# Two graph-attention layers, each followed by a mixture-of-experts feed-forward stage

A Trainium2 kernel in raw Bass, and a series of changes to it. Each change is traced through the code, then its result is given.

The kernel keeps all 2,048 node rows in `x`, works in `C` = 4 chunks of `CT` = 4 tiles, and writes one instruction stream per engine inside one block. PE fills the eight PSUM banks with transposes, projections, attention sums and expert layers; ACT copies most of them out; DVE normalises, builds masks and gates; Pool adds results into `x`; SP and Pool issue the loads. The first layer is followed by eight experts with a top-two gate, the second by experts routed per group of 32 rows. Every order between engines is a hand-counted semaphore: PE's `use` waits until a bank's last content was copied out, and ACT's `got` counts the fills of a bank. The same SBUF and PSUM space serves several phases, so the counts also say when bytes may be reused.

## The inputs

The reference program's inputs, by name, type and shape:

~~~text
x: float32 [2048, 128]
adj: int32 [2048, 2048]
L0_gnn_W: float32 [128, 128]
L0_gnn_b: float32 [128]
L0_gnn_a: float32 [4, 64]
L0_ffn_Wg: float32 [8, 128]
L0_ffn_bg: float32 [8]
L0_ffn_W1: float32 [8, 512, 128]
L0_ffn_b1: float32 [8, 512]
L0_ffn_W2: float32 [8, 128, 512]
L0_ffn_b2: float32 [8, 128]
L1_gnn_W: float32 [128, 128]
L1_gnn_a: float32 [64, 1]
L1_ffn_route_id: int32 [64]
L1_ffn_Wi: float32 [256, 128]
L1_ffn_bi: float32 [256]
L1_ffn_Wr: float32 [2, 16, 256, 256]
L1_ffn_br: float32 [2, 16, 256]
L1_ffn_Ws: float32 [2, 1, 256, 256]
L1_ffn_bs: float32 [2, 1, 256]
L1_ffn_Wo: float32 [128, 256]
L1_ffn_bo: float32 [128]
~~~

## The kernel

This version passes the check below. Parts that the changes do not touch are left out, as marked.

~~~python
from contextlib import ExitStack
import numpy as np
import concourse.bass as bass
from concourse import mybir
ALU = mybir.AluOpType
ACT = mybir.ActivationFunctionType
F32 = mybir.dt.float32
BF16 = mybir.dt.bfloat16
I32 = mybir.dt.int32
AX_X = mybir.AxisListType.X
RMAX = bass.bass_isa.ReduceOp.max
P = 128
N = 2048
T = N // P
CT = 4
C = T // CT
CW = CT * P
H = 4
DH = P // H
V1 = DH + 1
PARTS = 3
VW = PARTS * V1
QT = 4
Q = T // QT
E0 = 8
HC = 4
E1 = 16
HID = 256
KC = HID // P
L = 2
GRP = 32
GT = P // GRP
EPS = 1e-5
SLOPE = 0.2
BIG = 2.0 ** 40
SHIFT = 60.0
LIFT = 15.0
NEG = -3.0e38
XC = P + 2 * H
XM = XC + 1
class Count:
    def __init__(self):
        self.n, self.off, self.bank = {}, {}, {}
    def event(self, name, by=1):
        self.n[name] = self.n.get(name, 0) + by
        return self.at(name)
    def at(self, name):
        return self.off.get(name, 0) + self.n.get(name, 0)
    def fill(self, b, name):
        self.event(name)
        self.bank[b] = (name, self.n[name])
    def freed(self, b):
        name, n = self.bank[b]
        return name, self.off.get(name, 0) + n
    def enter(self, i, first, per):
        self.at_entry = dict(self.n), dict(self.off), dict(self.bank)
        for name, by in per.items():
            self.off[name] = (i - first) * by + self.off.get(name, 0)
    def leave(self, turns, per):
        n0, off0, bank0 = self.at_entry
        made = {name: n - n0.get(name, 0) for name, n in self.n.items() if n != n0.get(name, 0)}
        assert made == per, (made, per)
        for b, (name, n) in self.bank.items():
            assert bank0.get(b) in ((name, n), (name, n - per.get(name, 0))), (b, name)
        for name, by in per.items():
            self.off[name] = (turns - 1) * by + off0.get(name, 0)
def gnn_moe_stack(nc, a, out):
    with ExitStack() as ctx:
        def sb(name, shape, dt=F32):
            return ctx.enter_context(nc.sbuf_tensor(name, shape, dt))
        def sem(name):
            return ctx.enter_context(nc.semaphore(name))
# ... lines 73 to 94 left out
        def in_arena(parts, *dims):
            n = int(np.prod(dims))
            at[0] += n
            return arena[0:parts, at[0] - n:at[0]]
# ... lines 99 to 158 left out
        sc2 = sb("sc2", [P, CT, E0])
        first_i = sb("first_i", [P, E0], I32)
        first_w = sb("first_w", [P, E0])
        oh = sb("oh", [P, 2, CT, E0])
        key = sb("key", [P, CT, E0])
        gst = sb("gst", [P, 8, CT])
        comb = sb("comb", [P, CT, E0])
        routing = sb("routing", [P, CW])
        combT = routing[0:E0, :].rearrange("e (t i) -> e t i", t=CT)
        ohx = routing[:, 0:CW // 2].bitcast(BF16)
        route = sb("route", [1, N // GRP], I32)
        route16 = sb("route16", [P, N // GRP], I32)
        routef = sb("routef", [P, N // GRP])
        chan_i = sb("chan_i", [P, 1], I32)
        chan = sb("chan", [P, 1])
        above_g = sb("above_g", [P, P // GRP - 1])
        onehot = sb("onehot", [P, N // GRP])
        bank = [ctx.enter_context(nc.psum_tensor(f"bank{b}", [P, 512], F32)) for b in range(8)]
        bankb = [t[:, :].bitcast(BF16) for t in bank]
        full = [sem(f"bank{b}_full") for b in range(8)]
        s_x = [sem(f"x_chunk{c}_loaded") for c in range(C)]
        s_w = sem("first_projection_loaded")
        s_w2 = sem("small_weights_loaded")
        s_wp = [sem(f"expert_pair_slot{r}_loaded") for r in range(2)]
        s_w1 = sem("second_mixture_loaded")
        s_adj = [sem(f"adj_slot{r}_loaded") for r in range(4)]
        s_sel = [sem(f"selected_weights_slot{r}_loaded") for r in range(2 * L * GT)]
        s_const = sem("constants_ready")
        s_pool = sem("gpsimd_step_done")
        s_dve = sem("vector_step_done")
        s_brep = sem("bias_replicated")
# ... lines 190 to 222 left out
        NW = 4 + 2 * H + 2
        NW2 = 6 + 2 * PARTS
        NW1 = 5
        NC = 8
        ROWS = (range(6, 8), range(8, 10), range(10, 13), range(13, T))
        HB = (2, 3, 6, 7)
        BANK3 = 2 * C + C * E0
        BANK5 = C * (E0 // 2 + 1)
        FFN_Y = C * (E0 + 1)
        block = ctx.enter_context(nc.Block())
        def more(ap, n):
            return ap.unsqueeze(len(ap.shape)).to_broadcast([*ap.shape, n])
        def split(engine, h, then):
# ... lines 236 to 243 left out
            if h:
                engine.wait_ge(s_u, h)
            engine.tensor_tensor(u6[:, :, h, :, 2, :], f, u6[:, :, h, :, 1, :], ALU.subtract).then_inc(s_u, 1)
        @block.sync
        def _(sp):
# ... lines 249 to 262 left out
            sp.dma_start(brow, a["gb0"].to_broadcast([P, P])).then_inc(s_w, 16)
            sp.dma_start(wgT[:, :], a["wgT"]).then_inc(s_w2, 16)
            sp.dma_start(bg[:, :], a["bg"]).then_inc(s_w2, 16)
            sp.dma_start(b1[:, :, :], a["b1"]).then_inc(s_w2, 16)
            sp.dma_start(b2[:, :], a["b2"]).then_inc(s_w2, 16)
            sp.dma_start(route[:, :], a["route"]).then_inc(s_w2, 16)
            sp.dma_start(route16[:, :], a["route"].to_broadcast([P, N // GRP])).then_inc(s_w2, 16)
            for g in range(PARTS):
                rows = slice(g * GRP, g * GRP + E1)
                sp.dma_start(brs[rows, :], a["br"]).then_inc(s_w2, 16)
                sp.dma_start(bsr[rows, :], a["bs"].to_broadcast([E1, L * HID])).then_inc(s_w2, 16)
            sp.wait_ge(s_u, H)
            sp.wait_ge(s_arg, 2)
            def load_pair(c, h, wait):
                if wait:
                    sp.wait_ge(full[5], c * (H + 1) + (h if h >= 2 else h - 1))
                e = slice(2 * h, 2 * h + 2)
                sp.dma_start(w1[:, h % 2, :, :], a["w1T"][:, e, :]).then_inc(s_wp[h % 2], 16)
                sp.dma_start(w2[:, h % 2, :, :, :], a["w2T"][:, e, :, :]).then_inc(s_wp[h % 2], 16)
# ... lines 282 to 292 left out
            def select(pair, wait):
                for r in range(2):
                    for l in range(L):
                        for g in range(GT):
                            s = (r * L + l) * GT + g
                            e = sp.value_load(route[0:1, bass.ds(pair * 2 * GT + r * GT + g, 1)], min_val=0,
                                              max_val=E1 - 1)
                            if wait:
                                sp.wait_ge(full[3 + 2 * r],
# ... lines 302 to 312 left out
        def _(pool):
            nc.gpsimd.memset(ident[:, :], 0.0).then_inc(s_pool, 1)
            for m in (asel[0], asel[1]):
                nc.gpsimd.memset(m[:, :], 0.0).then_inc(s_const, 1)
            nc.gpsimd.memset(ones[:, :], 1.0).then_inc(s_const, 1)
            for i, v in enumerate((SHIFT, SLOPE * SHIFT, -SHIFT, -SLOPE * SHIFT)):
                last = nc.gpsimd.memset(consts[:, i:i + 1], v)
            last.then_inc(s_const, 1)
            nc.gpsimd.iota(first_i[:, :], pattern=[[-1, E0]], base=E0, channel_multiplier=0).then_inc(s_pool, 1)
            nc.gpsimd.iota(chan_i[:, :], pattern=[[0, 1]], base=0, channel_multiplier=1).then_inc(s_pool, 1)
            pool.wait_ge(s_pool, 3)
            nc.gpsimd.affine_select(out=ident[:, :], in_=ident[:, :], compare_op=ALU.not_equal, fill=1.0,
                                    base=0, pattern=[[-1, P]], channel_multiplier=1).then_inc(s_pool, 1)
            nc.gpsimd.tensor_copy(first_w[:, :], first_i[:, :]).then_inc(s_const, 1)
            nc.gpsimd.tensor_copy(chan[:, :], chan_i[:, :]).then_inc(s_const, 1)
            pool.wait_ge(s_pool, 4)
            nc.gpsimd.tensor_copy(identb[:, :], ident[:, :]).then_inc(s_const, 1)
            nc.gpsimd.memset(ysb[:, 0:2, :], 0.0)
            nc.gpsimd.memset(pmax[:, :], 0.0).then_inc(s_const, 1)
            def load_rows(r):
                if r >= 4:
                    pool.wait_ge(full[7], r - 3 + (0 if r < 8 else 2 if r < 12 else 3))
                pool.dma_start(adj[:, r % 4, :], a["adj"][r * P:(r + 1) * P, :]).then_inc(s_adj[r % 4], 16)
            for r in range(8):
                load_rows(r)
            pool.wait_ge(s_w, 16 * NW)
            for c in range(C):
                pool.wait_ge(s_xn, c + 1)
                xi = x[:, c * CT:(c + 1) * CT, :]
                nc.gpsimd.tensor_tensor(xi, xi, brow.unsqueeze(1).to_broadcast([P, CT, P]),
                                        ALU.add).then_inc(s_xb, 1)
            pool.wait_ge(s_pm, 1)
            nc.gpsimd.partition_all_reduce(gmax[:, :], pmax[:, :], P, RMAX).then_inc(s_gm, 1)
            pool.wait_ge(s_exp, 1)
            k = Count()
            def then(ins):
                ins.then_inc(s_split, 1)
                pool.wait_ge(s_split, k.event("split"))
            for h in range(1, H):
                split(nc.gpsimd, h, then)
                for r in {1: range(8, 10), 2: range(10, 12), 3: range(12, T)}[h]:
                    load_rows(r)
            pool.wait_ge(s_w2, 16 * NW2)
            then(nc.gpsimd.tensor_tensor(brs, brs, bsr, ALU.add))
            for g in range(1, P // GRP):
                then(nc.gpsimd.tensor_scalar(above_g[:, g - 1:g], chan[:, 0:1], float(g * GRP), -1.0, ALU.is_ge,
                                             ALU.mult))
            for g in range(1, PARTS):
                then(nc.gpsimd.tensor_copy(bpart, brs))
                then(nc.gpsimd.tensor_scalar(bpart, bpart, above_g[:, g - 1:g], None, ALU.mult))
                then(nc.gpsimd.tensor_tensor(brs, brs, bpart, ALU.add))
            nc.gpsimd.tensor_copy(bparts[:, :, :].rearrange("e l n -> e (l n)"), brs).then_inc(s_wc, 1)
            then(nc.gpsimd.tensor_scalar(above_g[:, :], above_g[:, :], float(GRP), None, ALU.mult))
            for g in range(1, P // GRP):
                then(nc.gpsimd.tensor_tensor(chan[:, :], chan[:, :], above_g[:, g - 1:g], ALU.add))
            for n in range(FFN_Y):
                c, e = divmod(n, E0 + 1)
                pool.wait_ge(ev["y"], n + 1)
                if e:
                    pool.wait_ge(s_acc, n)
                xi = x[:, c * CT:(c + 1) * CT, :]
                nc.gpsimd.tensor_tensor(xi, xi, ysb[:, e % 3, :].rearrange("p (t d) -> p t d", d=P),
                                        ALU.add).then_inc(s_acc, 1)
                if c == C - 1 and e in (2, 3, 5, E0):
                    g = (2, 3, 5, E0).index(e)
                    tiles = slice(g * CT, (g + 1) * CT)
                    pool.wait_ge(s_exp, 3 + g)
                    nc.gpsimd.tensor_tensor(v1[:, tiles, 0:P], whx1[:, tiles, 0:P],
                                            v1[:, tiles, P:P + 1].to_broadcast([P, CT, P]),
                                            ALU.mult).then_inc(s_u, 1)
            nc.gpsimd.tensor_copy(routef[:, :], route16[:, :]).then_inc(s_pool, 1)
            pool.wait_ge(s_pool, 5)
            nc.gpsimd.tensor_scalar(onehot[:, :], routef[:, :], chan[:, 0:1], None,
                                    ALU.is_equal).then_inc(s_pool, 1)
            pool.wait_ge(s_w1, 16 * NW1)
            for l in range(L):
                for kc in range(KC):
                    d = ws[:, l, kc * HID + kc * P:kc * HID + (kc + 1) * P]
                    nc.gpsimd.tensor_tensor(d, d, ident[:, :], ALU.add).then_inc(s_wc, 1)
            pool.wait_ge(s_pool, 6)
            outv = out.rearrange("(t p) d -> p t d", p=P)
            for c in range(C):
                nc.gpsimd.tensor_copy(ohx.rearrange("e (g i) -> e g i", i=GRP),
                                      more(onehot[:, c * CT * GT:(c + 1) * CT * GT], GRP)).then_inc(s_ohx, 1)
                pool.wait_ge(s_xn, 3 * C + c + 1)
                xi = x[:, c * CT:(c + 1) * CT, :]
                nc.gpsimd.tensor_tensor(xi, xi, bo.unsqueeze(1).to_broadcast([P, CT, P]),
                                        ALU.add).then_inc(s_xb, 1)
                pool.wait_ge(s_xb, C + c + 1)
                for i in range(CT):
                    pool.wait_ge(ev["y"], FFN_Y + c * CT + i + 1)
                    xi = x[:, c * CT + i, :]
                    nc.gpsimd.tensor_tensor(xi, xi, ysb[:, 0, i * P:(i + 1) * P], ALU.add).then_inc(s_acc, 1)
                pool.wait_ge(s_acc, FFN_Y + c * CT + CT)
                pool.dma_start(outv[:, c * CT:(c + 1) * CT, :],
                               x[:, c * CT:(c + 1) * CT, :]).then_inc(s_out, 16)
            pool.wait_ge(s_out, 16 * C)
        @block.tensor
        def _(pe):
            k = Count()
            mm = nc.tensor.matmul
            def use(b, event):
                if b in k.bank:
                    name, v = k.freed(b)
                    pe.wait_ge(ev[name], v)
                k.fill(b, event)
            def ln_transpose(b=6, src=xn):
                pe.wait_ge(s_xn, k.event("xn"))
                use(b, "hTc")
                for i in range(CT):
                    last = nc.tensor.transpose(bank[b][:, i * P:(i + 1) * P], src[:, i, :], ident[:, :])
                last.then_inc(full[b], 1)
            def normalised():
                pe.wait_ge(ev["hTc"], k.at("hTc"))
            def mask_rows(r):
                pe.wait_ge(s_adj[r % 4], 16 * (r // 4 + 1))
                for half in range(2):
                    b = 6 + half
                    use(b, "mask")
                    for j in range(T // 2):
                        jt = half * T // 2 + j
                        last = nc.tensor.transpose(bankb[b][:, j * P:(j + 1) * P],
                                                   adj[:, r % 4, jt * P:(jt + 1) * P], identb[:, :])
                    last.then_inc(full[b], 1)
            def project(s, c):
                pe.wait_ge(ev["hTc"], s * 2 * C + c + 1)
                for i in range(CT):
                    b = 2 + i // 2
                    if i % 2 == 0:
                        use(b, "proj")
                    t = c * CT + i
                    last = mm(bank[b][:, (i % 2) * XM:(i % 2) * XM + XC + s], hT[:, t * P:(t + 1) * P],
                              wxs[s][:, 0:XC + s], start=True, stop=True)
                    if i % 2:
                        last.then_inc(full[b], 1)
            def source_row(h, c):
                b = 6 + h % 2
                use(b, "rows")
                mm(bank[b][:, :], wrep[:, h, :], hT[:, bass.ts(c, CW)], start=True,
                   stop=True).then_inc(full[b], 1)
            def attend(h):
                use(0, "att")
                use(1, "att")
                for q in range(Q):
                    pe.wait_ge(s_ind, k.event("ind"))
                    for j in range(QT):
                        t = q * QT + j
# ... lines 460 to 470 left out
            def scores():
                ln_transpose()
                normalised()
                use(4, "sc")
                for i in range(CT):
                    o = bank[4][:, i * E0:(i + 1) * E0]
                    mm(o, hTc[:, i * P:(i + 1) * P], wgT[:, :], start=True, stop=False)
                    last = mm(o, ones[0:1, :], bg[:, :], start=False, stop=True)
                last.then_inc(full[4], 1)
            def combine():
                pe.wait_ge(s_comb, k.event("comb"))
                use(6, "combT")
                for i in range(CT):
                    last = nc.tensor.transpose(bank[6][0:E0, i * P:(i + 1) * P], comb[:, i, :], ident[:, :])
                last.then_inc(full[6], 1)
                pe.wait_ge(ev["combT"], k.at("combT"))
                use(5, "y")
                for i in range(CT):
                    last = mm(bank[5][:, i * P:(i + 1) * P], combT[:, i, :], b2[:, :], start=True, stop=True)
                last.then_inc(full[5], 1)
            def first_layer(pair):
                s = pair % 2
                pe.wait_ge(s_wp[s], k.event(f"pair{s}", 32))
                for e in (2 * pair, 2 * pair + 1):
                    for c in range(HC):
                        b = HB[c]
                        use(b, "hid")
                        mm(bank[b][:, :], w1[:, s, e % 2, c * P:(c + 1) * P], hTc[:, :], start=True,
                           stop=True).then_inc(full[b], 1)
            def second_layer(pair):
                s = pair % 2
                for e in (2 * pair, 2 * pair + 1):
                    b = 4 + e % 2
                    use(b, "y")
                    pe.wait_ge(ev["hid"], k.at("hid") - (HC if e % 2 == 0 else 0))
                    for i in range(CT):
                        for c in range(HC):
                            last = mm(bank[b][:, i * P:(i + 1) * P], hid[:, e % 2, c, i * P:(i + 1) * P],
                                      w2[:, s, e % 2, c, :], start=(c == 0), stop=(c == HC - 1))
                    last.then_inc(full[b], 1)
            pe.wait_ge(s_const, NC)
            for r in range(CT):
                mask_rows(r)
                if r == 1:
                    ln_transpose(6, xn)
            pe.wait_ge(s_w, 16 * NW)
            pe.wait_ge(s_brep, 1)
            use(6, "ext")
            mm(bank[6][:, 0:8], wnat[0], asel[0][:, :], start=True, stop=True)
            mm(bank[6][:, 8:16], wnat[1], asel[1][:, :], start=True, stop=True)
            mm(bank[6][:, 16:24], brep, asel[0][:, :], start=True, stop=True).then_inc(full[6], 1)
            pe.wait_ge(ev["ext"], 1)
            for c in range(1, C + 1):
                if c < C:
                    ln_transpose((6, 4)[c % 2], (xn, odiv)[c % 2])
                project(0, c - 1)
            pe.wait_ge(s_rep, H)
            for h in range(H):
                source_row(h, 0)
            pe.wait_ge(s_wsq, 1)
            use(6, "bound")
            mm(bank[6][:, 0:2 * H + 1], ones[:, :], wsq[:, :], start=True, stop=True).then_inc(full[6], 1)
            for r in range(CT, CT + 2):
                mask_rows(r)
            for h in range(H):
                pe.wait_ge(s_u, h + 1)
                attend(h)
                source_row(h, 1)
                for r in ROWS[h]:
                    mask_rows(r)
            def chunk0(next_rows):
                scores()
                first_layer(0)
                for h in range(H):
                    attend(h)
                    source_row(h, next_rows)
                    if h:
                        first_layer(h)
                    second_layer(h)
                    if h == 0:
                        combine()
            pe.wait_ge(s_w2, 16 * NW2)
            chunk0(2)
            per = {"att": 8, "ind": 16, "rows": 4, "xn": 1, "hTc": 1, "sc": 1, "comb": 1, "combT": 1,
                   "hid": 32, "y": 9, "pair0": 64, "pair1": 64}
            with pe.Fori(2, C) as c:
                k.enter(c, 2, per)
                chunk0((c + 1) % C)
                k.leave(C - 2, per)
            def attend1(t, prob=prob, ready=s_prob):
                if t == 0:
                    use(0, "att")
                    use(1, "att")
                pe.wait_ge(ready, k.event("prob0" if ready is s_prob0 else "prob"))
                for i in range(CT):
                    b, o = (0, i * (P + 1)) if i < 3 else (1, 0)
                    last = mm(bank[b][:, o:o + P + 1], prob[:, t % 8, i * P:(i + 1) * P], v1[:, t, :],
                              start=(t == 0 and i in (0, 3)), stop=(t == T - 1), skip_group_check=True)
                    if t == T - 1 and i >= 2:
                        last.then_inc(full[b], 1)
                if t % QT == QT - 1 and t < T - 1:
                    last.then_inc(s_probf, 1)
            def ready(b):
                name, v = k.freed(b)
                pe.wait_ge(ev[name], v)
            def hidden(i):
                b = 2 + i % 2 * 2
                use(b, "htt")
                for m in range(KC):
                    last = mm(bank[b][:, m * P:(m + 1) * P], wiT[:, m * P:(m + 1) * P],
                              hTc[:, i * P:(i + 1) * P], start=True, stop=True)
                last.then_inc(full[b], 1)
            def layer(i, l):
# ... lines 584 to 591 left out
                for g in range(GT):
                    s = (r * L + l) * GT + g
                    pe.wait_ge(s_sel[s], k.event(f"sel{r}{l}{g}", 16))
                    for kc in range(KC):
                        c = kc * P + g * GRP
# ... lines 597 to 600 left out
            def turn(i):
                b = 2 + i % 2 * 2
                ready(b + 1)
                use(b, "htt")
                for kc in range(KC):
                    last = nc.tensor.transpose(bank[b][:, kc * P:(kc + 1) * P],
                                               hn[:, i % 2, kc * P:(kc + 1) * P], ident[:, :])
                last.then_inc(full[b], 1)
            def output(i):
                r, b = i % 2, 3 + i % 2 * 2
                ready(b - 1)
                use(b, "y")
                for kc in range(KC):
                    last = mm(bank[b][:, 0:P], htt[:, r, L, kc * P:(kc + 1) * P], woT[:, kc, :],
                              start=(kc == 0), stop=(kc == KC - 1))
                last.then_inc(full[b], 1)
            def prepare1(c):
                ln_transpose()
                project(1, c)
                if c == 0:
                    pe.wait_ge(s_rep, 2 * H)
                if c < 2:
                    for h in range(H):
                        source_row(h, c)
            def quad(q):
                pe.wait_ge(s_u, H + 1 + q)
                for t in range(q * QT, (q + 1) * QT):
                    attend1(t, prob0, s_prob0)
            scores()
            for h in range(H):
                if h == 3:
                    quad(0)
                first_layer(h)
                if h in (1, 2):
                    prepare1(h)
                second_layer(h)
                if h == 0:
                    combine()
                    prepare1(0)
            quad(1)
            prepare1(3)
            for q in range(2, Q):
                quad(q)
            pe.wait_ge(s_wc, 1 + L * KC)
            def chunk1(next_rows):
                for t in range(QT):
                    attend1(t)
                ln_transpose()
                normalised()
                pe.wait_ge(s_ohx, k.event("ohx"))
                hidden(0)
                for i in range(CT):
                    for l in range(L):
                        layer(i, l)
                        attend1(QT + 3 * i + 2 * l)
                        if i == 0 and l == 0:
                            for h in range(H):
                                source_row(h, next_rows)
                        turn(i)
                        if l == 0:
                            attend1(QT + 3 * i + 1)
                    if i < CT - 1:
                        hidden(i + 1)
                    output(i)
            chunk1(2)
            per = {"att": 2, "prob": 16, "rows": 4, "xn": 1, "hTc": 1, "ohx": 1, "htt": 20, "y": 4}
            per.update({f"sel{r}{l}{g}": 32 for r in range(2) for l in range(L) for g in range(GT)})
            with pe.Fori(2, C) as c:
                k.enter(c, 2, per)
                chunk1((c + 1) % C)
                k.leave(C - 2, per)
            ln_transpose()
            normalised()
            pe.wait_ge(s_ohx, k.event("ohx"))
            for i in range(0, CT, 2):
                pair = (i, i + 1)
# ... lines 677 to 686 left out
        def _(act):
            k = Count()
            af = nc.scalar.activation
            def got(b):
                act.wait_ge(full[b], k.event(f"full{b}"))
            def ln_out(c=None, b=6):
                got(b)
                af(hTc[:, :] if c is None else hT[:, c * CW:(c + 1) * CW], bank[b][:, :],
                   ACT.Copy).then_inc(ev["hTc"], 1)
            def mask_rows(r):
                for half in range(2):
                    b = 6 + half
                    got(b)
                    af(maskT[:, half * 8:(half + 1) * 8, r * P:(r + 1) * P],
                       bankb[b].rearrange("p (j i) -> p j i", i=P), ACT.Copy).then_inc(ev["mask"], 1)
            def project(whx, c):
                for half in range(2):
                    b = 2 + half
                    got(b)
                    n = whx.shape[2]
                    af(whx[:, c * CT + 2 * half:c * CT + 2 * half + 2, :],
                       bank[b][:, 0:2 * XM].rearrange("p (t k) -> p t k", t=2)[:, :, 0:n],
                       ACT.Copy).then_inc(ev["proj"], 1)
            def source_row(h):
                got(6 + h % 2)
                af(sbc[:, h, :], bank[6 + h % 2][:, :], ACT.Copy).then_inc(ev["rows"], 1)
            def source_rows1(parity):
                for h in range(H):
                    got(6 + h % 2)
                    af(rows1[:, bass.ds((parity * H + h) * CW, CW)], bank[6 + h % 2][:, :], ACT.Exp,
                       bias=nmx[:, h:h + 1], scale=SLOPE).then_inc(ev["rows"], 1)
            def sums(*widths):
                v = k.event("sums") - 1
                if not (isinstance(v, int) and v <= 0):
                    act.wait_ge(s_attf, v)
                o = 0
                for b, w in enumerate(widths):
# ... lines 724 to 726 left out
            def y_slot(slots):
                v = k.event("y") - slots
                if not (isinstance(v, int) and v <= 0):
                    act.wait_ge(s_acc, v)
            def scores():
                ln_out()
                got(4)
                af(sc[:, :, :], bank[4][:, 0:CT * E0].rearrange("p (t e) -> p t e", e=E0),
                   ACT.Copy).then_inc(ev["sc"], 1)
            def gate():
                act.wait_ge(s_gap, k.event("gap"))
                af(gst[:, 3, :], gst[:, 2, :], ACT.Exp).then_inc(s_gex, 1)
            def combine():
                got(6)
                af(combT[:, :, :], bank[6][0:E0, :].rearrange("p (t i) -> p t i", i=P),
                   ACT.Copy).then_inc(ev["combT"], 1)
                y_slot(3)
                got(5)
                af(ysb[:, 2, :], bank[5][:, :], ACT.Copy).then_inc(ev["y"], 1)
            def first_layer(pair):
                for e in (2 * pair, 2 * pair + 1):
                    for c in range(HC):
                        got(HB[c])
                        af(hid[:, e % 2, c, :], bank[HB[c]][:, :], ACT.Relu,
                           bias=b1[:, e, c:c + 1]).then_inc(ev["hid"], 1)
            def second_layer(e):
                if e == 0:
                    act.wait_ge(s_comb, k.event("comb"))
                y_slot(3)
                got(4 + e % 2)
                for i in range(CT):
                    last = af(ysb[:, (e if e < 2 else e + 1) % 3, i * P:(i + 1) * P],
                              bank[4 + e % 2][:, i * P:(i + 1) * P], ACT.Copy, scale=comb[:, i, e:e + 1])
                last.then_inc(ev["y"], 1)
            for r in range(CT):
                mask_rows(r)
                if r == 1:
                    ln_out(0)
            got(6)
            af(wxs[0][:, P:XC], bank[6][:, 0:8], ACT.Copy)
            af(wxs[1][:, P:XC], bank[6][:, 8:16], ACT.Copy)
            af(bac[:, :], bank[6][:, 16:24], ACT.Copy).then_inc(ev["ext"], 1)
            for c in range(1, C + 1):
                if c < C:
                    ln_out(c, (6, 4)[c % 2])
                project(whx0, c - 1)
            for h in range(H):
                source_row(h)
            got(6)
            af(wnorm[:, :], bank[6][:, 0:2 * H + 1], ACT.Copy).then_inc(ev["bound"], 1)
            act.wait_ge(s_arg, 1)
            af(bd[:, :, :, 0], dsh[:, :, :], ACT.Exp, bias=consts[:, 0:1])
            af(bd[:, :, :, 1], dsh[:, :, :], ACT.Exp, bias=consts[:, 1:2], scale=SLOPE).then_inc(s_exp, 1)
            act.wait_ge(s_arg, 2)
            af(ab[:, :, :, 0], arg[:, :, :, 0], ACT.Exp, bias=consts[:, 2:3])
            af(ab[:, :, :, 1], arg[:, :, :, 1], ACT.Exp, bias=consts[:, 3:4]).then_inc(s_exp, 1)
            def above(n, h, q):
                if isinstance(n, int) and n == 0:
                    pass
                elif q < Q - 1:
                    act.wait_ge(s_indf, n * (Q - 1) + (q + 1 - (Q - 1)))
                else:
                    act.wait_ge(full[1], n)
                for j in range(QT):
                    last = af(ind[:, q, 1, j, :], sbc[:, h, :], ACT.Relu, bias=nd[:, q * QT + j, h:h + 1],
                              scale=BIG)
                last.then_inc(s_above, 1)
            def head(c, h):
                above(c * H + h + 1, (h + 1) % H, 1)
                sums(4 * VW, 4 * VW)
                source_row(h)
            for q in range(1, Q):
                above(0, 0, q)
                if q < 3:
                    mask_rows(CT + q - 1)
            act.wait_ge(s_xb, C)
            for h in range(H):
                head(0, h)
                if h == 2:
                    act.wait_ge(s_u, H)
                rows = list(ROWS[h])
                for q in (2, 3):
                    for r in rows[q - 2:q - 1]:
                        mask_rows(r)
                    above(h + 1, (h + 1) % H, q)
                for r in rows[2:]:
                    mask_rows(r)
            per = {"sums": 4, "full0": 4, "full1": 4, "full6": 12, "full7": 10, "full4": 5, "gap": 1, "comb": 1,
                   "full5": 5, "y": 9, "full2": 8, "full3": 8}
            act.wait_ge(s_w2, 16 * NW2)
            act.wait_ge(s_wc, 1)
            def chunk0(c):
                scores()
                first_layer(0)
                gate()
                for h in range(H):
                    head(c, h)
                    if h:
                        first_layer(h)
                    for e in (2 * h, 2 * h + 1):
                        above(c * H + h + 1, (h + 1) % H, 2 + e % 2)
                        second_layer(e)
                    if h == 0:
                        combine()
            chunk0(1)
            with act.Fori(2, C) as c:
                k.enter(c, 2, per)
                chunk0(c)
                k.leave(C - 2, per)
            def prepare1(c):
                tiles = slice(c * CT, (c + 1) * CT)
                ln_out(c)
                project(whx1, c)
                act.wait_ge(ev["proj"], 2 * C + 2 * (c + 1))
                act.wait_ge(s_nmx, 1)
                for h in range(H):
                    af(nd[:, tiles, h], whx1[:, tiles, P + H + h], ACT.Exp, bias=nmx[:, h:h + 1], scale=-SLOPE)
                af(v1[:, tiles, P], whx1[:, tiles, XC], ACT.Exp, bias=nmx[:, H:H + 1]).then_inc(s_exp, 1)
                if c < 2:
                    source_rows1(c)
# ... lines 847 to 860 left out
            def hidden(i):
                b = 2 + i % 2 * 2
                got(b)
                for m in range(KC):
                    last = af(htt[:, i % 2, 0, m * P:(m + 1) * P], bank[b][:, m * P:(m + 1) * P], ACT.Relu,
                              bias=bi[:, m:m + 1])
                last.then_inc(ev["htt"], 1)
            def layer(i):
                b = 3 + i % 2 * 2
                got(b)
                af(hn[:, i % 2, :], bank[b][:, 0:HID], ACT.Relu).then_inc(ev["htt"], 1)
            def turn(i, l):
                b = 2 + i % 2 * 2
                got(b)
                af(htt[:, i % 2, l + 1, :], bank[b][:, 0:HID], ACT.Copy).then_inc(ev["htt"], 1)
            def output(i):
                b = 3 + i % 2 * 2
                y_slot(CT)
                got(b)
                af(ysb[:, 0, i * P:(i + 1) * P], bank[b][:, 0:P], ACT.Copy).then_inc(ev["y"], 1)
            per = {"sums": 1, "full0": 1, "full1": 1, "full6": 3, "full7": 2, "full2": 6, "full3": 6,
                   "full4": 6, "full5": 6, "y": 4}
# ... lines 883 to 912 left out
        def _(dve):
            k = Count()
            v = nc.vector
            def then(ins):
                ins.then_inc(s_dve, 1)
                dve.wait_ge(s_dve, k.event("dve"))
            def statistics(t0, at=0):
                for i in range(CT):
                    last = v.bn_stats(out=halves[:, at + i, :], in_=x[:, t0 + i, :])
                return last
# ... lines 923 to 930 left out
            def deviations(n):
                moments_of(n)
                then(v.tensor_scalar(var[:, 0:n], var[:, 0:n], 1.0 / P, EPS, ALU.mult, ALU.add))
                inverse_root(n)
            def scale(t0, to=xn, at=0):
                for i in range(CT):
                    last = v.tensor_scalar(to[:, i, :], x[:, t0 + i, :], means[:, at + i:at + i + 1],
                                           rstd[:, at + i:at + i + 1], ALU.subtract, ALU.mult)
                last.then_inc(s_xn, 1)
# ... lines 940 to 947 left out
            def norm(c, unit):
                dve.wait_ge(ev["hTc"], unit)
                if not isinstance(c, int):
                    v.memset(waited[:, :], 0.0)
                then(statistics(c * CT))
                deviations(CT)
                scale(c * CT)
# ... lines 955 to 959 left out
            for c in range(C):
# ... lines 961 to 963 left out
                if c == 0:
                    dve.wait_ge(s_const, NC)
                    dve.wait_ge(s_w, 16 * NW)
                    v.tensor_scalar(brep, ones[:, :], bcol[:, 0:1], None, ALU.mult).then_inc(s_brep, 1)
            dve.wait_ge(ev["ext"], 1)
            def replicate(s):
                for h in range(H):
                    v.tensor_scalar(wrep[:, h, :], ones[:, :], wxs[s][:, P + h:P + h + 1], None,
                                    ALU.mult).then_inc(s_rep, 1)
# ... lines 973 to 978 left out
            def indicate(c, h, quads=range(Q)):
                n = c * H + h
                cs = bass.ts(c, CW)
                for q in quads:
# ... lines 983 to 986 left out
                    else:
                        dve.wait_ge(ev["rows"], n + 1)
                        if not (isinstance(n, int) and n == 0):
                            dve.wait_ge(s_indf, (n - 1) * (Q - 1) + 1)
# ... lines 991 to 995 left out
                    v.tensor_tensor(ind[:, q, 1, :, :], maskT[:, q * QT:(q + 1) * QT, cs], ind[:, q, 0, :, :],
                                    ALU.subtract).then_inc(s_ind, 1)
            dve.wait_ge(ev["proj"], 2 * C)
            S0, D0 = whx0[:, :, P:P + H], whx0[:, :, P + H:P + 2 * H]
# ... lines 1000 to 1004 left out
            g0 = gmax[:, :].unsqueeze(1).to_broadcast([P, T, H])
            v.tensor_tensor(dsh[:, :, :], D0, g0, ALU.subtract).then_inc(s_arg, 1)
            then(v.tensor_tensor(gb[:, :], gmax[:, :], bsum[:, :], ALU.add))
            then(v.tensor_tensor(zt[:, :, :], S0, gb[:, :].unsqueeze(1).to_broadcast([P, T, H]), ALU.add))
            then(v.scalar_tensor_tensor(zm[:, :, :], zt[:, :, :], SLOPE, zt[:, :, :], ALU.mult, ALU.max))
            v.tensor_tensor(arg[:, :, :, 0], zt[:, :, :], zm[:, :, :], ALU.subtract)
            v.scalar_tensor_tensor(arg[:, :, :, 1], zt[:, :, :], SLOPE, zm[:, :, :], ALU.mult,
                                   ALU.subtract).then_inc(s_arg, 1)
            dve.wait_ge(ev["mask"], 2 * CT)
            indicate(0, 0, range(1))
            dve.wait_ge(s_exp, 1)
            split(v, 0, then)
            def merge(c, h):
# ... lines 1018 to 1020 left out
                then(v.tensor_tensor(red[:, :, :], a4[:, :, 1, :], a4[:, :, 2, :], ALU.add))
                v.tensor_tensor(red[:, :, :], red[:, :, :], a4[:, :, 0, :], ALU.add).then_inc(s_attf, 1)
                dve.wait_ge(s_attf, n + 1)
                dve.wait_ge(s_exp, 2)
# ... lines 1025 to 1033 left out
            def best(c, unit):
# ... lines 1035 to 1037 left out
                for r in range(2):
# ... lines 1039 to 1043 left out
                    if r == 0:
                        then(v.scalar_tensor_tensor(sc2[:, :, :], oh[:, 0, :, :], NEG, sc[:, :, :], ALU.mult,
                                                    ALU.add))
                        src = sc2
                v.tensor_tensor(gst[:, 2, :], gst[:, 1, :], gst[:, 0, :], ALU.subtract).then_inc(s_gap, 1)
            def gate(c, unit):
                dve.wait_ge(s_gex, unit - C + 1)
                then(v.tensor_scalar(gst[:, 5, :], gst[:, 3, :], 1.0, None, ALU.add))
                then(v.reciprocal(gst[:, 6, :], gst[:, 5, :]))
                then(v.tensor_tensor(gst[:, 7, :], gst[:, 3, :], gst[:, 6, :], ALU.mult))
                v.tensor_tensor(key[:, :, :], oh[:, 1, :, :], more(gst[:, 7, :], E0), ALU.mult)
                then(v.tensor_tensor(sc2[:, :, :], oh[:, 0, :, :], more(gst[:, 6, :], E0), ALU.mult))
                v.tensor_tensor(comb[:, :, :], key[:, :, :], sc2[:, :, :], ALU.add).then_inc(s_comb, 1)
            for h in range(H):
                indicate(0, h, range(0 if h else 1, Q))
# ... lines 1059 to 1085 left out
            v.tensor_scalar(nmx[:, 0:H], var[:, 0:H], -SLOPE, LIFT, ALU.mult, ALU.add)
            v.tensor_scalar(nmx[:, H:H + 1], var[:, H:H + 1], -1.0, None, ALU.mult).then_inc(s_nmx, 1)
            replicate(1)
            def norm1(c):
                dve.wait_ge(s_acc, (c + 1) * (E0 + 1))
                dve.wait_ge(ev["hTc"], 2 * C + c)
                then(statistics(c * CT))
                deviations(CT)
                scale(c * CT)
# ... lines 1095 to 1127 left out
            for q in range(Q):
                if q == 0:
                    dve.wait_ge(ev["rows"], H * (C + 2))
                if q == Q - 1:
                    dve.wait_ge(ev["rows"], H * (C + 3))
                    probabilities(1, True, range(1))
                dve.wait_ge(s_exp, 3 + q)
# ... lines 1135 to 1138 left out
            def rest(c):
                merge1(c - 1)
                norm(c - 1, c - 1 + 3 * C)
                probabilities(c, False, range(1, Q))
            with dve.Fori(1, C - 1) as c:
                k.enter(c, 1, per)
                rest(c)
                dve.wait_ge(ev["rows"], c * H + H * (C + 3))
                probabilities(c + 1, False, range(1))
                k.leave(C - 2, per)
# ... lines 1149 to 1151 left out
def kernel(**inputs):
# ... lines 1153 to 1173 left out
    for name, v in lay.items():
        v = np.ascontiguousarray(v)
        arrays[f"in_{name}"] = v
        args[name] = nc.dram_tensor(f"in_{name}", v.shape, mybir.dt.from_np(v.dtype), kind="ExternalInput").ap()
    out = nc.dram_tensor("out_x", (N, P), F32, kind="ExternalOutput").ap()
# ... lines 1179 to 1182 left out
~~~

## The check

Each version is built for the chip and then run in the instruction-level simulator with its race detector on. The run must end, and the outputs must be finite and agree with the reference within bounds. A version can fail by a data race (a PSUM bank conflict among them), a semaphore race, a deadlock, NaN or inf, wrong values, a read of memory that it has not written, or a refusal by the build. The simulator fills memory that was never written with NaN and refuses most reads of bytes that still belong to an earlier tile.

## Change 1, to the kernel above

~~~diff
--- before.py
+++ after.py
@@ -327,7 +327,7 @@
             nc.gpsimd.tensor_copy(chan[:, :], chan_i[:, :]).then_inc(s_const, 1)
             pool.wait_ge(s_pool, 4)
             nc.gpsimd.tensor_copy(identb[:, :], ident[:, :]).then_inc(s_const, 1)
-            nc.gpsimd.memset(ysb[:, 0:2, :], 0.0)
+            nc.gpsimd.memset(bparts[:, :, :], 0.0)
             nc.gpsimd.memset(pmax[:, :], 0.0).then_inc(s_const, 1)
             def load_rows(r):
                 if r >= 4:
@@ -392,12 +392,12 @@
             pool.wait_ge(s_pool, 6)
             outv = out.rearrange("(t p) d -> p t d", p=P)
             for c in range(C):
-                nc.gpsimd.tensor_copy(ohx.rearrange("e (g i) -> e g i", i=GRP),
-                                      more(onehot[:, c * CT * GT:(c + 1) * CT * GT], GRP)).then_inc(s_ohx, 1)
                 pool.wait_ge(s_xn, 3 * C + c + 1)
                 xi = x[:, c * CT:(c + 1) * CT, :]
                 nc.gpsimd.tensor_tensor(xi, xi, bo.unsqueeze(1).to_broadcast([P, CT, P]),
                                         ALU.add).then_inc(s_xb, 1)
+                nc.gpsimd.tensor_copy(ohx.rearrange("e (g i) -> e g i", i=GRP),
+                                      more(onehot[:, c * CT * GT:(c + 1) * CT * GT], GRP)).then_inc(s_ohx, 1)
                 pool.wait_ge(s_xb, C + c + 1)
                 for i in range(CT):
                     pool.wait_ge(ev["y"], FFN_Y + c * CT + i + 1)
@@ -511,19 +511,17 @@
             pe.wait_ge(s_const, NC)
             for r in range(CT):
                 mask_rows(r)
-                if r == 1:
-                    ln_transpose(6, xn)
             pe.wait_ge(s_w, 16 * NW)
             pe.wait_ge(s_brep, 1)
             use(6, "ext")
             mm(bank[6][:, 0:8], wnat[0], asel[0][:, :], start=True, stop=True)
             mm(bank[6][:, 8:16], wnat[1], asel[1][:, :], start=True, stop=True)
             mm(bank[6][:, 16:24], brep, asel[0][:, :], start=True, stop=True).then_inc(full[6], 1)
-            pe.wait_ge(ev["ext"], 1)
-            for c in range(1, C + 1):
+            for c in range(C + 1):
                 if c < C:
                     ln_transpose((6, 4)[c % 2], (xn, odiv)[c % 2])
-                project(0, c - 1)
+                if c:
+                    project(0, c - 1)
             pe.wait_ge(s_rep, H)
             for h in range(H):
                 source_row(h, 0)
@@ -637,9 +635,8 @@
                 if h == 0:
                     combine()
                     prepare1(0)
-            quad(1)
             prepare1(3)
-            for q in range(2, Q):
+            for q in range(1, Q):
                 quad(q)
             pe.wait_ge(s_wc, 1 + L * KC)
             def chunk1(next_rows):
@@ -760,16 +757,15 @@
                 last.then_inc(ev["y"], 1)
             for r in range(CT):
                 mask_rows(r)
-                if r == 1:
-                    ln_out(0)
             got(6)
             af(wxs[0][:, P:XC], bank[6][:, 0:8], ACT.Copy)
             af(wxs[1][:, P:XC], bank[6][:, 8:16], ACT.Copy)
             af(bac[:, :], bank[6][:, 16:24], ACT.Copy).then_inc(ev["ext"], 1)
-            for c in range(1, C + 1):
+            for c in range(C + 1):
                 if c < C:
                     ln_out(c, (6, 4)[c % 2])
-                project(whx0, c - 1)
+                if c:
+                    project(whx0, c - 1)
             for h in range(H):
                 source_row(h)
             got(6)
~~~

The change clears `bparts` instead of `ysb[:, 0:2, :]`, moves the `ohx` copy, the chunk-0 transpose and `quad(1)` later, and drops PE's explicit wait on `ev["ext"]`. Two things are to be checked: whether `project(0, 0)` reads `wxs[0]` only after ACT has written its extra columns, and whether every partition of `brs` and `bsr` read by Pool's full-height operations has been written.

PE fills bank 6 with the three small products under `("ext", 1)`. At c = 0, `ln_transpose(6, xn)` calls `use(6, "hTc")`, which waits for `ev["ext"]` 1, raised by ACT's copy to `bac` behind both `wxs` copies. `project(0, 0)` comes one turn later and also waits for `ev["hTc"]` 1. The dropped wait is contained in `use`, and this place holds.

SP loads `brs` and `bsr` in rows 0–15, 32–47 and 64–79 only. Pool's `tensor_tensor(brs, brs, bsr, ALU.add)` runs over full height, which is 128 partitions, since `bpart` is scaled by the `[P, 1]` column of `above_g`. Both are `L * HID` = 512 elements wide, the width of one `ysb` slot, and `act.wait_ge(s_wc, 1)` keeps ACT from writing `ysb` until the staging has been copied out. The removed memset of `ysb[:, 0:2, :]` was what filled the other 80 partitions.

Clearing `bparts` touches only the destination. Pool's first add therefore reads rows of `ysb` that nothing has written; on a chip, leftover bytes would reach `bparts`.

Verdict: it reads memory that it has not written, or goes out of bounds.

Result: the version read memory that it had not written, or went out of bounds.

~~~text
RuntimeError: Attempt to read data for sbuf tensor ysb (id: 14) accessed memory that's partially uninitialized
~~~

## Change 2, to the kernel above

~~~diff
--- before.py
+++ after.py
@@ -392,12 +392,12 @@
             pool.wait_ge(s_pool, 6)
             outv = out.rearrange("(t p) d -> p t d", p=P)
             for c in range(C):
-                nc.gpsimd.tensor_copy(ohx.rearrange("e (g i) -> e g i", i=GRP),
-                                      more(onehot[:, c * CT * GT:(c + 1) * CT * GT], GRP)).then_inc(s_ohx, 1)
                 pool.wait_ge(s_xn, 3 * C + c + 1)
                 xi = x[:, c * CT:(c + 1) * CT, :]
                 nc.gpsimd.tensor_tensor(xi, xi, bo.unsqueeze(1).to_broadcast([P, CT, P]),
                                         ALU.add).then_inc(s_xb, 1)
+                nc.gpsimd.tensor_copy(ohx.rearrange("e (g i) -> e g i", i=GRP),
+                                      more(onehot[:, c * CT * GT:(c + 1) * CT * GT], GRP)).then_inc(s_ohx, 1)
                 pool.wait_ge(s_xb, C + c + 1)
                 for i in range(CT):
                     pool.wait_ge(ev["y"], FFN_Y + c * CT + i + 1)
@@ -511,19 +511,17 @@
             pe.wait_ge(s_const, NC)
             for r in range(CT):
                 mask_rows(r)
-                if r == 1:
-                    ln_transpose(6, xn)
             pe.wait_ge(s_w, 16 * NW)
             pe.wait_ge(s_brep, 1)
             use(6, "ext")
             mm(bank[6][:, 0:8], wnat[0], asel[0][:, :], start=True, stop=True)
             mm(bank[6][:, 8:16], wnat[1], asel[1][:, :], start=True, stop=True)
             mm(bank[6][:, 16:24], brep, asel[0][:, :], start=True, stop=True).then_inc(full[6], 1)
-            pe.wait_ge(ev["ext"], 1)
-            for c in range(1, C + 1):
+            for c in range(C + 1):
                 if c < C:
                     ln_transpose((6, 4)[c % 2], (xn, odiv)[c % 2])
-                project(0, c - 1)
+                if c:
+                    project(0, c - 1)
             pe.wait_ge(s_rep, H)
             for h in range(H):
                 source_row(h, 0)
@@ -637,9 +635,8 @@
                 if h == 0:
                     combine()
                     prepare1(0)
-            quad(1)
             prepare1(3)
-            for q in range(2, Q):
+            for q in range(1, Q):
                 quad(q)
             pe.wait_ge(s_wc, 1 + L * KC)
             def chunk1(next_rows):
@@ -760,16 +757,15 @@
                 last.then_inc(ev["y"], 1)
             for r in range(CT):
                 mask_rows(r)
-                if r == 1:
-                    ln_out(0)
             got(6)
             af(wxs[0][:, P:XC], bank[6][:, 0:8], ACT.Copy)
             af(wxs[1][:, P:XC], bank[6][:, 8:16], ACT.Copy)
             af(bac[:, :], bank[6][:, 16:24], ACT.Copy).then_inc(ev["ext"], 1)
-            for c in range(1, C + 1):
+            for c in range(C + 1):
                 if c < C:
                     ln_out(c, (6, 4)[c % 2])
-                project(whx0, c - 1)
+                if c:
+                    project(whx0, c - 1)
             for h in range(H):
                 source_row(h)
             got(6)
~~~

The change moves the `ohx` copy behind the bias add, moves the chunk-0 transpose into the projection loop without the explicit `ev["ext"]` wait, and puts `quad(1)` after `prepare1(3)`. Two things are to be checked: whether `project(0, 0)` is ordered after ACT's writes of `wxs[0]`, and whether `prepare1(3)` can finish without any step that waits for `quad(1)`.

The `ext` fill records bank 6 under `("ext", 1)`. At c = 0, `use(6, "hTc")` waits for `ev["ext"]` 1, which ACT raises with the `bac` copy after both `wxs` copies. `project(0, 0)` follows at c = 1 and waits for `ev["hTc"]` 1, from `ln_out(0)`, later still on ACT. Counts agree: ACT's sixth `got(6)` meets PE's sixth fill of bank 6. The order is kept.

`prepare1(3)` needs `norm1(3)`, whose waits are `s_acc` 36 and `ev["hTc"]` 11. Pool reaches add 36 after `s_exp` 3, 4 and 5, from `prepare1(0)` to `prepare1(2)`; its wait for 6 comes after that add. PE has already issued `second_layer(3)`. The projection uses banks 6, 2 and 3, while `quad(1)` accumulates in banks 0 and 1 and raises only `s_probf`, which none of these waits counts. Quad 3 reuses the `t % 8` slots of `quad(1)`, but its DVE turn waits for `s_exp` 6, which `prepare1(3)` raises, so that turn is behind `norm1(3)`.

The `ohx` copy now follows `s_xn` 13 + c. PE's `ln_transpose()` of that chunk waits for the same count before `s_ohx`, and `norm` waits for `ev["hTc"]`, so no circle arises.

Verdict: it passes the check.

Result: the version passed the check.

## Change 3, on top of change 2

~~~diff
--- before.py
+++ after.py
@@ -380,11 +380,13 @@
                     nc.gpsimd.tensor_tensor(v1[:, tiles, 0:P], whx1[:, tiles, 0:P],
                                             v1[:, tiles, P:P + 1].to_broadcast([P, CT, P]),
                                             ALU.mult).then_inc(s_u, 1)
+            pool.wait_ge(s_w2, 16 * NW2)
             nc.gpsimd.tensor_copy(routef[:, :], route16[:, :]).then_inc(s_pool, 1)
             pool.wait_ge(s_pool, 5)
             nc.gpsimd.tensor_scalar(onehot[:, :], routef[:, :], chan[:, 0:1], None,
                                     ALU.is_equal).then_inc(s_pool, 1)
             pool.wait_ge(s_w1, 16 * NW1)
+            nc.gpsimd.tensor_tensor(brs, brs, bsr, ALU.add).then_inc(s_wc, 1)
             for l in range(L):
                 for kc in range(KC):
                     d = ws[:, l, kc * HID + kc * P:kc * HID + (kc + 1) * P]
@@ -392,12 +394,12 @@
             pool.wait_ge(s_pool, 6)
             outv = out.rearrange("(t p) d -> p t d", p=P)
             for c in range(C):
+                nc.gpsimd.tensor_copy(ohx.rearrange("e (g i) -> e g i", i=GRP),
+                                      more(onehot[:, c * CT * GT:(c + 1) * CT * GT], GRP)).then_inc(s_ohx, 1)
                 pool.wait_ge(s_xn, 3 * C + c + 1)
                 xi = x[:, c * CT:(c + 1) * CT, :]
                 nc.gpsimd.tensor_tensor(xi, xi, bo.unsqueeze(1).to_broadcast([P, CT, P]),
                                         ALU.add).then_inc(s_xb, 1)
-                nc.gpsimd.tensor_copy(ohx.rearrange("e (g i) -> e g i", i=GRP),
-                                      more(onehot[:, c * CT * GT:(c + 1) * CT * GT], GRP)).then_inc(s_ohx, 1)
                 pool.wait_ge(s_xb, C + c + 1)
                 for i in range(CT):
                     pool.wait_ge(ev["y"], FFN_Y + c * CT + i + 1)
@@ -635,8 +637,9 @@
                 if h == 0:
                     combine()
                     prepare1(0)
+            quad(1)
             prepare1(3)
-            for q in range(1, Q):
+            for q in range(2, Q):
                 quad(q)
             pe.wait_ge(s_wc, 1 + L * KC)
             def chunk1(next_rows):
~~~

The change restores the earlier places of the `ohx` copy and `quad(1)`, and gives Pool another `s_w2` wait and another add of `bsr` into `brs` that increments `s_wc`. Two things are to be checked: whether the bytes of `brs` and `bsr` are free for that add at that point, and whether PE reads `ws` only after all `L * KC` identity adds.

The memset of `ysb[:, 0:2, :]` and ACT's `act.wait_ge(s_wc, 1)` ahead of its first `ysb` writes show `brs` and `bsr` staged in slots 0 and 1. By then Pool has waited for `ev["y"]` 36, so all of ACT's slot writes have landed. At n = 35 it also waited for `s_acc` 35, so the last adds reading slots 0 and 1, n = 33 and 34, are complete. ACT's next write of slot 0 is in `output`, after a PE fill that follows `s_ohx` 1, and Pool reads each column range only after that write. The bytes are free and the sum is never used.

`s_wc` now gets 1 + 1 + 4 = 6 increments, while PE waits for 5, which the third identity add reaches. However, `layer` is called only behind `pe.wait_ge(s_ohx, k.event("ohx"))`. The first `ohx` copy stands behind all four identity adds on Pool. The Trainium skill's GPSIMD page says a core starts the next instruction after finishing its share, and completion needs all eight cores. `s_ohx` 1 thus covers the fourth add.

Verdict: it passes the check.

Result: the version passed the check.

## Change 4, on top of change 3

~~~diff
--- before.py
+++ after.py
@@ -380,13 +380,11 @@
                     nc.gpsimd.tensor_tensor(v1[:, tiles, 0:P], whx1[:, tiles, 0:P],
                                             v1[:, tiles, P:P + 1].to_broadcast([P, CT, P]),
                                             ALU.mult).then_inc(s_u, 1)
-            pool.wait_ge(s_w2, 16 * NW2)
             nc.gpsimd.tensor_copy(routef[:, :], route16[:, :]).then_inc(s_pool, 1)
             pool.wait_ge(s_pool, 5)
             nc.gpsimd.tensor_scalar(onehot[:, :], routef[:, :], chan[:, 0:1], None,
                                     ALU.is_equal).then_inc(s_pool, 1)
             pool.wait_ge(s_w1, 16 * NW1)
-            nc.gpsimd.tensor_tensor(brs, brs, bsr, ALU.add).then_inc(s_wc, 1)
             for l in range(L):
                 for kc in range(KC):
                     d = ws[:, l, kc * HID + kc * P:kc * HID + (kc + 1) * P]
~~~

The change removes Pool's second `s_w2` wait before the `routef` copy and the later add of `bsr` into `brs` with its `s_wc` increment. Two things are to be checked: whether the load of `route16` is complete before Pool copies it into `routef`, and whether the remaining `s_wc` increments reach the `1 + L * KC` for which PE waits.

`route16` is one of the loads that raise `s_w2`: `wgT`, `bg`, `b1`, `b2`, `route`, `route16`, and two per group for `PARTS` = 3, which makes `NW2` = 12. Pool's stream still contains `pool.wait_ge(s_w2, 16 * NW2)` before its first add of `bsr` into `brs`. That is 192, the full total, and as the Trainium skill's DMA page states, only the full count means the data has landed. The `routef` copy comes later in the same stream, after the loop over `FFN_Y` = 36. The removed wait repeated a condition already met.

In the remaining code `s_wc` is raised once by the copy of `brs` into `bparts` and once per identity add in the loops over `L` = 2 and `KC` = 2. That makes 1 + 4 = 5, and PE waits for `1 + L * KC` = 5, so the fifth increment is the last identity add. ACT's `act.wait_ge(s_wc, 1)` needs only the `bparts` copy, which stands before those loops. Nothing printed reads the result of the removed add, so both counts close.

Verdict: it passes the check.

Result: the version passed the check.
